# A change to a kernel

A Trainium2 kernel in raw Bass. Each change is traced through the code before it is run; then its result is given, and at the end why.

## The inputs

From the reference program:

~~~python
kernel_name = 'mk_xattn_ffn_d2_seqx_r8_66b887'
~~~

The reference program's inputs, by name, type and shape:

~~~text
x: float32 [4, 256, 512]
ctx_4096: float32 [4, 1601, 512]
L0_xattn_Wq: float32 [512, 512]
L0_xattn_bq: float32 [512]
L0_xattn_Wk: float32 [512, 512]
L0_xattn_bk: float32 [512]
L0_ffn_w_up: float32 [2048, 512]
L0_ffn_w_down: float32 [512, 2048]
L1_xattn_Wq: float32 [512, 4096]
L1_xattn_Wk: float32 [512, 512]
L1_xattn_Wv: float32 [512, 512]
L1_xattn_Wo: float32 [4096, 512]
L1_ffn_base_W: float32 [512, 512]
L1_ffn_gate_W: float32 [28, 512]
L1_ffn_lora_A: float32 [28, 8, 512]
L1_ffn_lora_B: float32 [28, 512, 8]
~~~

## The kernel

This version passes the check below. Parts that the changes do not touch are left out, as marked.

~~~python
import concourse.bass as bass
from concourse import mybir
from contextlib import ExitStack
import math
fp32 = mybir.dt.float32
fp16 = mybir.dt.float16
bf16 = mybir.dt.bfloat16
u32 = mybir.dt.uint32
ALU = mybir.AluOpType
ACT = mybir.ActivationFunctionType
AX = mybir.AxisListType
NB = 4
NTOK = 256
QT = NTOK // 128
NT = NB * QT
D = 512
DC = D // 128
NC = 1601
# ... lines 19 to 23 left out
KVH = 4
GRP = 8
HD = 128
NK = NTOK + NC
KT1 = -(-NK // 128)
NCP = NC + NC % 2
NKP = NTOK + NCP
# ... lines 31 to 34 left out
SX = 64.0
SW = 1024.0
SQ = 512.0
SP_ = 4096.0
def banks(n):
    return [(o, min(512, n - o)) for o in range(0, n, 512)]
CUT0 = banks(NC)
def mm3(nc, out, a, b, start, stop):
    nc.tensor.matmul(out, a[0], b[0], start=start, stop=False)
    nc.tensor.matmul(out, a[0], b[1], start=False, stop=False)
    return nc.tensor.matmul(out, a[1], b[0], start=False, stop=stop)
class Chain:
    def __init__(self, eng, sem, base=0):
        self.eng, self.sem, self.base, self.n = eng, sem, base, 0
    def __call__(self, ins):
        self.n += 1
        ins.then_inc(self.sem, 1)
        self.eng.wait_ge(self.sem, self.base + self.n)
# ... lines 53 to 58 left out
        last = row_moments(nc, K, n)
    chain(last)
    for n in range(NT):
        last = nc.vector.bn_aggr(mv[:, n, :], K["st"][:, n, :])
# ... lines 63 to 73 left out
def build(nc, x, ctx4, Wq0, bq0, Wk0, bk0, Wup, Wdn, Wq1, Wk1, Wv1, Wo1, baseW, gateW, loraA, loraB, out):
    k_scr = nc.dram_tensor("k_scr", (NB, KVH, 128, 2 * NCP), fp16, kind="Internal").ap()
    v_scr = nc.dram_tensor("v_scr", (NB, KVH, 128, KT0 * 2 * HD), fp16, kind="Internal").ap()
# ... lines 77 to 81 left out
        ps = keep.enter_context(nc.psum_tensor("ps", [128, 8, 512], fp32))
        K = {
            "id32": sbk("id32", [128, 128], fp32),
            "id16": sbk("id16", [128, 128], fp16),
            "x": sbk("x_all", [128, NT, D], fp32),
            "wk": sbk("wk_split", [128, 2, DC, 512], fp16),
            "wv": sbk("wv_split", [128, 2, DC, 512], fp16),
# ... lines 89 to 114 left out
def prepare(nc, ps, K, M, x, ctx4, Wq0, bq0, Wk0, bk0, Wk1, Wv1):
    with ExitStack() as c:
        def sb(name, shape, dt):
            return c.enter_context(nc.sbuf_tensor(name, shape, dt))
        def sem(name):
            return c.enter_context(nc.semaphore(name))
# ... lines 121 to 200 left out
def attention0(nc, ps, K, M, ctx4, Wq1, Wo1, Wup, Wdn, k_scr, v_scr, wq_scr, wo_scr):
    with ExitStack() as c:
        def sb(name, shape, dt):
            return c.enter_context(nc.sbuf_tensor(name, shape, dt))
        def sem(name):
            return c.enter_context(nc.semaphore("a_" + name))
# ... lines 207 to 210 left out
        pT = sb("probT0", [128, 2, KT0, 128], fp16)
# ... lines 212 to 216 left out
        qT = sb("qT0", [128, 2, DC, NTOK], fp16)
# ... lines 218 to 222 left out
        mx = sb("mx0", [128, QT, 8], fp32)
        rs = sb("rs0", [128, QT, 4], fp32)
# ... lines 225 to 239 left out
        NP = 16
# ... lines 241 to 246 left out
        xln_ready, chain_s = sem("xln_ready"), sem("chain")
        q_hi, q_lo = sem("q_hi"), sem("q_lo")
        s_ready, s_free, bias_ready = sem("s_ready"), sem("s_free"), sem("bias_ready")
# ... lines 250 to 306 left out
        def _(act):
# ... lines 308 to 313 left out
            def natural_hi(kt):
                nc.scalar.activation(nat[0:rows(kt), 0, kt, :], raw[0:rows(kt), kt, :], ACT.Copy,
                                     scale=SX).then_inc(nat_hi, 1)
# ... lines 317 to 322 left out
            def weights_hi(b, i):
                if i:
                    store_piece(b, i - 1)
                if i + 1 < NP:
                    load_piece(b, i + 1)
                act.wait_ge(w_loaded[i % 2], 16 * (b * (NP // 2) + i // 2 + 1))
                act.wait_ge(w_stored[i % 2], 16 * (b * (NP // 2) + i // 2 + 1))
                nc.scalar.activation(wspl[:, i % 2, 0, :], wraw[:, i % 2, :], ACT.Copy, scale=SW).then_inc(w_hi, 1)
            def exps(b, q, some):
                if some[0] == 0:
                    act.wait_ge(bias_ready, b * QT + q + 1)
                for j in some:
                    o, w = CUT0[j]
                    nc.scalar.activation(prob[:, o:o + w], ps[:, j, 0:w], ACT.Exp, bias=mx[:, q, 6:7],
                                         scale=1.0 / (SQ * SX), accum_out=rs[:, q, j:j + 1]).then_inc(s_free, 1)
            def keys_hi(b, h, some=range(4)):
                if some[0] == 0:
                    act.wait_ge(k_stored[h % 2], 16 * (2 * b + h // 2 + 1))
                for j in some:
                    o, w = CUT0[j]
                    act.wait_ge(p_ready, p_at(b, "k", h, j))
                    nc.scalar.activation(kst[:, h % 2, 0, o:o + w], pbank(pj["k", h, j])[:, 0:w], ACT.Copy,
                                         scale=1.0 / SW).then_inc(p_hi, 1)
# ... lines 346 to 359 left out
            with act.Fori(0, NB) as b:
# ... lines 361 to 370 left out
                for q in range(QT):
                    act.wait_ge(t_ready, t_at(b, "ln", q))
                    nc.scalar.activation(xT[:, 0, :, q * 128:(q + 1) * 128],
                                         tbank(tj["ln", q]).rearrange("p (c n) -> p c n", c=DC), ACT.Copy,
                                         scale=SX).then_inc(t_hi, 1)
                keys_hi(b, 0)
                for i in range(DC):
                    n = pj["q", i]
                    act.wait_ge(p_ready, p_at(b, "q", i))
                    nc.scalar.activation(q32[:, i, :], pbank(n)[:, 0:NTOK], ACT.Identity, bias=M["qb"][:, i:i + 1],
                                         scale=SQ / math.sqrt(D) / (SX * SW)).then_inc(p_free[n % 2], 1)
# ... lines 382 to 404 left out
        def _(dve):
            def lo(dst, src, scale, hi, done):
                nc.vector.scalar_tensor_tensor(dst, src, scale, hi, ALU.mult, ALU.subtract).then_inc(done, 1)
            def bias(b, q, h, chain):
# ... lines 409 to 433 left out
            def weights_lo(b, i):
                dve.wait_ge(w_hi, b * NP + i + 1)
                lo(wspl[:, i % 2, 1, :], wraw[:, i % 2, :], SW, wspl[:, i % 2, 0, :], w_lo)
# ... lines 437 to 445 left out
            def row_sum(b, q, chain):
                dve.wait_ge(s_free, 4 * (b * QT + q + 1) + 4)
                chain(nc.vector.reduce_sum(mx[:, q, 7:8], rs[:, q, :], AX.X))
                chain(nc.vector.reciprocal(mx[:, q, 7:8], mx[:, q, 7:8]))
                chain(nc.vector.tensor_scalar(mx[:, q, 7:8], mx[:, q, 7:8], 1.0 / (SP_ * SX), None, ALU.mult))
# ... lines 451 to 523 left out
        def _(pe):
# ... lines 525 to 536 left out
            def scores(b, q, some=range(4)):
                for j in some:
                    o, w = CUT0[j]
                    pe.wait_ge(s_free, 4 * (b * QT + q) + j + 1)
                    for i in range(DC):
                        last = mm3(nc, ps[:, j, 0:w], [qT[:, s, i, q * 128:(q + 1) * 128] for s in range(2)],
                                   [ctT[:, s, i, o:o + w] for s in range(2)], i == 0, i == DC - 1)
                if j == 3:
                    last.then_inc(s_ready, 1)
            def keys(b, h):
# ... lines 547 to 552 left out
            def turn(b, q, groups):
                for g in groups:
                    if g == 0:
                        pe.wait_ge(s_free, 4 * (b * QT + q + 1) + 4)
                    out = t_take(b, "p", q, g)
                    for kt in range(4 * g, min(4 * g + 4, KT0)):
                        o = (kt - 4 * g) * 128
                        last = nc.tensor.transpose(out[0:rows(kt), o:o + 128], prob[:, kt * 128:kt * 128 + rows(kt)],
                                                   K["id32"][:, :])
                    last.then_inc(t_ready, 1)
            def attend(b, q):
                out = p_take(b, "pv", q)
                n = tj["p", q, NG - 1]
                pe.wait_ge(t_free[n % 2], b * (TJ // 2) + n // 2 + 2)
                n = tj["p", q, NG - 2]
                pe.wait_ge(t_free[n % 2], b * (TJ // 2) + n // 2 + 2)
                for kt in range(KT0):
                    r = rows(kt)
                    last = mm3(nc, out, [pT[0:r, s, kt, :] for s in range(2)], [nat[0:r, s, kt, :] for s in range(2)],
                               kt == 0, kt == KT0 - 1)
                last.then_inc(p_ready, 1)
# ... lines 574 to 629 left out
def ffn0(nc, ps, K, Wup, Wdn):
    with ExitStack() as c:
        def sb(name, shape, dt):
            return c.enter_context(nc.sbuf_tensor(name, shape, dt))
        def sem(name):
            return c.enter_context(nc.semaphore("f_" + name))
# ... lines 636 to 643 left out
        with ExitStack() as w:
# ... lines 645 to 714 left out
            def _(act):
                n = 0
                for t in range(NWT):
                    for i in range(DC):
                        act.wait_ge(tr_s, n + 1)
                        nc.scalar.activation(upT[:, i, t * 512:(t + 1) * 512], ps[:, n % 4, 0:256].bitcast(bf16),
                                             ACT.Copy, scale=-1.0).then_inc(ev_s, 1)
                        n += 1
                for t in range(NWT):
                    for i in range(FC // 4):
                        act.wait_ge(tr_s, n + 1)
                        nc.scalar.activation(dnT[:, 4 * i:4 * i + 4, t * 128:(t + 1) * 128],
                                             ps[:, n % 4, 0:256].bitcast(bf16).rearrange("p (f n) -> p f n", f=4),
                                             ACT.Copy, scale=-1.0).then_inc(ev_s, 1)
# ... lines 729 to 737 left out
        unit = sb("unit", [128, QT], fp32)
        sh = sb("shf", [128, QT, 4], fp32)
        (chain_s, xq_ready, xt_ready, xt_done, up_ready, relu_done,
         hb_ready, ht_ready, ht_done, dn_ready, dn_done, unit_ready) = (sem(n) for n in (
# ... lines 742 to 747 left out
        def _(pe):
            pe.sem_inc(xt_done, 1)
            pe.sem_inc(dn_done, 1)
            pe.sem_inc(ht_done, 2)
            pe.sem_inc(relu_done, 4)
# ... lines 753 to 796 left out
        def _(act):
            def tokens(n, q):
                act.wait_ge(xt_ready, n + 1)
                nc.scalar.activation(xqT[:, q].rearrange("p c n -> p (c n)"), ps[:, 6, 0:256].bitcast(bf16),
                                     ACT.Copy).then_inc(xt_done, 1)
            def relu(n, q):
                act.wait_ge(unit_ready, n + 1)
                for j in range(4):
                    act.wait_ge(up_ready, 4 * n + j + 1)
                    nc.scalar.activation(hr[:, q, j * 512:(j + 1) * 512], ps[:, j, :], ACT.Relu,
                                         scale=unit[:, q:q + 1]).then_inc(relu_done, 1)
            def hidden(n):
                for g in range(4):
                    act.wait_ge(ht_ready, 4 * n + g + 1)
                    nc.scalar.activation(hT[:, 4 * g:4 * g + 4, :].rearrange("p t n -> p (t n)"),
                                         ps[:, 4 + g % 2, 0:256].bitcast(bf16), ACT.Copy).then_inc(ht_done, 1)
# ... lines 813 to 827 left out
        def _(dve):
# ... lines 829 to 833 left out
            def quantised_tokens(b, chain):
# ... lines 835 to 840 left out
                for q in range(QT):
# ... lines 842 to 847 left out
                    chain(nc.vector.tensor_scalar(xln[:, q, :], xln[:, q, :], sx[:, q, 1:2], MAGIC, ALU.mult, ALU.add))
                    nc.vector.tensor_scalar(xq[:, q, :], xln[:, q, :], MAGIC, 127.0, ALU.subtract,
                                            ALU.min).then_inc(xq_ready, 1)
            def quantised_hidden(n, q, chain, first=False):
                if not first:
# ... lines 853 to 855 left out
                chain(nc.vector.tensor_tensor_reduce(out=hq[:, :], in0=hr[:, q, :], in1=hr[:, q, :], scale=1.0, scalar=0.0,
                                                     op0=ALU.mult, op1=ALU.max, accum_out=sh[:, q, 0:1]))
                chain(nc.vector.tensor_scalar(sh[:, q, 0:1], sh[:, q, 0:1], sh[:, q, 3:4], None, ALU.max))
                chain(nc.vector.reciprocal(sh[:, q, 1:2], sh[:, q, 0:1]))
                chain(nc.vector.tensor_scalar(sh[:, q, 1:2], sh[:, q, 1:2], 127.0, None, ALU.mult))
                nc.vector.tensor_scalar(sh[:, q, 2:3], sh[:, q, 0:1], tot[:, 1, 1:2], 1.0 / 127.0, ALU.mult, ALU.mult)
                chain(nc.vector.tensor_scalar(hq[:, :], hq[:, :], sh[:, q, 1:2], MAGIC, ALU.mult, ALU.add))
                nc.vector.tensor_scalar(hb[:, q, :], hq[:, :], MAGIC, 127.0, ALU.subtract, ALU.min).then_inc(hb_ready, 1)
            def result(n, q):
                dve.wait_ge(dn_ready, n + 1)
                nc.vector.scalar_tensor_tensor(xs(n), ps[:, 7, :], sh[:, q, 2:3], xs(n), ALU.mult,
                                               ALU.add).then_inc(dn_done, 1)
            def body(b, more):
                chain = Chain(dve, chain_s, b * CHF + CHX + CHH)
                if more:
                    quantised_tokens(b + 1, chain)
                quantised_hidden(b * QT + 1, 1, chain)
                if more:
                    unit_of(1)
                result(b * QT, 0)
                if more:
                    quantised_hidden(b * QT + 2, 0, chain)
                result(b * QT + 1, 1)
                assert chain.n == (CHF if more else CHH), chain.n
            chain = Chain(dve, chain_s)
            quantised_tokens(0, chain)
            unit_of(1)
            quantised_hidden(0, 0, chain, first=True)
            with dve.Fori(0, NB - 1) as b:
                body(b, True)
            body(NB - 1, False)
# ... lines 887 to 900 stand in the diff
        def sem(name):
            return c.enter_context(nc.semaphore("c_" + name))
# ... lines 903 to 910 stand in the diff
            sp.dma_start(wq[:, :, :, :, :].rearrange("p i c s n -> p (i c) (s n)"),
                         wq_scr[bass.ds(kv, 1)].rearrange("a i p n -> p (a i) n")).then_inc(wq_loaded, 16)
        def load_wo(sp, kv):
            sp.dma_start(wo[:, :, :, :].rearrange("p i s n -> p i (s n)"),
                         wo_scr[bass.ds(kv, 1)].rearrange("a i p n -> p (a i) n")).then_inc(wo_loaded, 16)
        def load_keys(sp, kv, b):
            sp.dma_start(kb[:, b % 2, :, NTOK:NKP],
# ... lines 918 to 924 stand in the diff
            load_keys(sp, 0, 0)
            load_values(sp, 0, 0)
# ... lines 927 to 959 stand in the diff
                    rest(i * 2 + e, e, True)
            rest(NU - 2, 0, True)
# ... lines 962 to 1125 stand in the diff
                nc.vector.scalar_tensor_tensor(xs, ps[:, WB + q, :], 1.0 / (SX * SW), xs, ALU.mult,
# ... lines 1127 to 1203 stand in the diff
            def query(u, h):
                tok = tokens(u)
# ... lines 1206 to 1259 stand in the diff
                    if h == 0:
                        pe.wait_ge(wo_taken, u * QT + q + 1)
                    last = mm3(nc, ps[:, WB + q, :], [oT[:, h % 2, s, q * 128:(q + 1) * 128] for s in range(2)],
                               [wo[:, h, s, :] for s in range(2)], h == 0, h == GRP - 1)
                    if h == GRP - 1:
                        last.then_inc(wo_ready, 1)
            def step(u, e, h, lags, more):
                G = u * GRP + h
                pe.wait_ge(q_lo, G + 1)
                if h == 0:
# ... lines 1270 to 1344 stand in the diff
            return c.enter_context(nc.sbuf_tensor(name + tag, shape, dt))
        def sem(name):
            return c.enter_context(nc.semaphore(tag + "n_" + name))
        xln = sb("xlnn", [128, NT, D], fp32)
        stats = stats_tiles(sb, "n")
        mv, ve, yh = stats
        var_ready, pow_ready, chain_s, xln_ready, t_ready, t_hi, t_lo = (
            sem(n) for n in ("var_ready", "pow_ready", "chain", "xln_ready", "t_ready", "t_hi", "t_lo"))
        block = c.enter_context(nc.Block())
        @block.sync
        def _(sp):
            loads(sp)
        @block.gpsimd
        def _(pool):
            pool.wait_ge(var_ready, 1)
            nc.gpsimd.tensor_tensor(yh[:, 0, :], ve[:, :], K["mhalf"][:, :], ALU.pow).then_inc(pow_ready, 1)
        @block.vector
        def _(dve):
            def low(n):
                dve.wait_ge(t_hi, n + 1)
                nc.vector.scalar_tensor_tensor(xT[:, 1, :, n * 128:(n + 1) * 128],
                                               ps[:, n % 4, :].rearrange("p (c n) -> p c n", c=DC), scale,
                                               xT[:, 0, :, n * 128:(n + 1) * 128], ALU.mult,
                                               ALU.subtract).then_inc(t_lo, 1)
            layer_norm_stats(nc, dve, Chain(dve, chain_s), K, stats, var_ready, pow_ready, range(NT))
            for n in range(NT):
                nc.vector.tensor_scalar(xln[:, n, :], K["x"][:, n, :], mv[:, n, 0:1], yh[:, 2, n:n + 1],
                                        ALU.subtract, ALU.mult).then_inc(xln_ready, 1)
                if n >= 3:
                    low(n - 3)
            for n in range(NT - 3, NT):
                low(n)
        @block.tensor
        def _(pe):
            for n in range(NT):
# ... lines 1380 to 1382 left out
                for i in range(DC):
                    last = nc.tensor.transpose(ps[:, n % 4, i * 128:(i + 1) * 128],
                                               xln[:, n, i * 128:(i + 1) * 128], K["id32"][:, :])
                last.then_inc(t_ready, 1)
        @block.scalar
        def _(act):
            for n in range(NT):
                act.wait_ge(t_ready, n + 1)
                nc.scalar.activation(xT[:, 0, :, n * 128:(n + 1) * 128],
                                     ps[:, n % 4, :].rearrange("p (c n) -> p c n", c=DC), ACT.Copy,
                                     scale=scale).then_inc(t_hi, 1)
def ffn1(nc, ps, K, baseW, gateW, loraA, loraB, out):
    GA = NE + NR
    HR = NR // 2
    with ExitStack() as c:
        def sb(name, shape, dt):
            return c.enter_context(nc.sbuf_tensor(name, shape, dt))
        def sem(name):
            return c.enter_context(nc.semaphore("d_" + name))
# ... lines 1402 to 1418 left out
        loaded = [sem(f"loaded{i}") for i in range(4)]
# ... lines 1420 to 1428 left out
        (iota_s, w_ready, w_hi, w_lo, ga_ready, ga_free, top_s, ex_ready, hg_ready, ht_ready, ht_hi, ht_lo,
         y_ready, y_free, chain_s) = (sem(n) for n in (
             "iota", "w_ready", "w_hi", "w_lo", "ga_ready", "ga_free", "top", "ex_ready", "hg_ready",
             "ht_ready", "ht_hi", "ht_lo", "y_ready", "y_free", "chain"))
        stored = [sem(f"stored{i}") for i in range(2)]
# ... lines 1434 to 1467 left out
                    nc.tensor.transpose(o[:, 0:NE], graw[:, i * 128:(i + 1) * 128], K["id32"][0:NE, 0:NE])
# ... lines 1469 to 1514 left out
        def _(act):
            for n, (dst, w, r) in enumerate(prep):
                act.wait_ge(w_ready, n + 1)
                nc.scalar.activation(dst[0], ps[0:r, n % 4, 0:w], ACT.Copy, scale=SW).then_inc(w_hi, 1)
            def exp_gap(n):
                act.wait_ge(top_s, n + 1)
                nc.scalar.activation(tf[:, n % 2, 3:4], tf[:, n % 2, 2:3], ACT.Exp).then_inc(ex_ready, 1)
            exp_gap(0)
            for n in range(NT):
                act.wait_ge(ht_ready, n + 1)
                nc.scalar.activation(hgT[:, n % 2, 0], ps[0:HR, n % 2, 0:256].rearrange("p (r n) -> p r n", r=2),
                                     ACT.Copy, scale=SX).then_inc(ht_hi, 1)
# ... lines 1527 to 1594 left out
~~~

## The check

Each version is built for the chip and then run in the instruction-level simulator with its race detector on. The run must end, and the outputs must be finite and agree with the reference within bounds. A version can fail by a data race, a semaphore race, a deadlock, NaN or inf, wrong values, a read of memory that it has not written, or a refusal by the build. The simulator fills memory that was never written with NaN and refuses most reads of bytes that still belong to an earlier tile.

## Change 1, to the kernel above

~~~diff
--- before.py
+++ after.py
@@ -887,14 +887,12 @@
 def attention1(nc, ps, K, k_scr, v_scr, wq_scr, wo_scr):
     NKA = KT1 * 128
     LAST = NK - (KT1 - 1) * 128
-    CHK = [(k, min(4, KT1 - k)) for k in range(0, KT1, 4)]
-    NCK = len(CHK)
+    CUT1 = banks(NK)
+    HALF = [(0, 1024), (1024, NK - 1024)]
     NU = KVH * NB
-    PAIR = [(k, min(2, KT1 - k)) for k in range(0, KT1, 2)]
-    NP = len(PAIR)
-    OB, WB = 4, 6
-    VW = 2 * HD + 2
-    OW = HD + 2
+    PV0 = 8
+    LEAD = 4
+    OB, QB, WB = 4, 5, 6
     with ExitStack() as c:
         def sb(name, shape, dt):
             return c.enter_context(nc.sbuf_tensor(name, shape, dt))
@@ -903,8 +901,8 @@
         xT = sb("xT1", [128, 2, DC, NB * NTOK], fp16)
         wq = sb("wq_s", [128, DC, 2, 2, 512], fp16)
         wo = sb("wo_s", [128, GRP, 2, 512], fp16)
-        kb = sb("keys", [128, 2, 2, NKA], fp16)
-        vb = sb("values", [128, 2, KT1, VW], fp16)
+        kb = sb("keys", [128, 2, 2, NKP], fp16)
+        vb = sb("values", [128, 2, KT1, 2 * HD], fp16)
         wq_loaded, wo_loaded = sem("wq_loaded"), sem("wo_loaded")
         k_loaded, v_loaded = [sem(f"k_loaded{e}") for e in range(2)], [sem(f"v_loaded{e}") for e in range(2)]
         def load_wq(sp, kv):
@@ -918,7 +916,7 @@
                          k_scr[b, bass.ds(kv, 1)].rearrange("h p (s n) -> p (h s) n", s=2)
                          ).then_inc(k_loaded[b % 2], 16)
         def load_values(sp, kv, b):
-            sp.dma_start(vb[:, b % 2, QT:KT1, 0:2 * HD], v_scr[b, bass.ds(kv, 1)].rearrange(
+            sp.dma_start(vb[:, b % 2, QT:KT1, :], v_scr[b, bass.ds(kv, 1)].rearrange(
                 "h p (t n) -> p (h t) n", t=KT0)).then_inc(v_loaded[b % 2], 16)
         def first_loads(sp):
             load_wq(sp, 0)
@@ -927,33 +925,25 @@
             load_wo(sp, 0)
         layer_norm_turned(nc, ps, K, xT, SX, "c", first_loads)
         qT = sb("qT1", [128, 2, 2, NTOK], fp16)
-        s32 = sb("scores", [128, 2, KT1, NTOK], fp32)
-        pT = sb("probT1", [128, 2, 2, KT1, NTOK], fp16)
-        acc = sb("acc", [128, 4, NTOK], fp32)
-        rm = sb("row_max", [128, NTOK], fp32)
-        mcol = sb("max_col", [128, QT], fp32)
-        mrow = sb("max_row", [128, NTOK], fp32)
-        rs = sb("rs1", [128, QT], fp32)
-        o32 = sb("o32", [128, QT, HD], fp32)
+        sc = sb("weights32", [128, QT, NK], fp32)
+        hl = sb("weights16", [128, QT, 2, NKA], fp16)
+        pT = sb("weightsT", [128, 2, 2 * KT1, NTOK], fp16)
+        mx = sb("row_max", [128, QT, 3], fp32)
+        rs = sb("row_sum", [128, QT, 4], fp32)
         oT = sb("oT", [128, 2, 2, NTOK], fp16)
-        lnp = sb("ln_p", [128, 1], fp32)
-        s_ready, s_copied, sub_done, e_done, h_done, lo_done = (
-            sem(n) for n in ("s_ready", "s_copied", "sub_done", "e_done", "h_done", "lo_done"))
-        q_ready, q_hi, q_lo, rm_ready, mt_ready, mc_ready, mb_ready, mb_done = (
-            sem(n) for n in ("q_ready", "q_hi", "q_lo", "rm_ready", "mt_ready", "mc_ready", "mb_ready", "mb_done"))
-        pv_done, o_done, ot_ready, ot_hi, ot_lo, chain_s = (
-            sem(n) for n in ("pv_done", "o_done", "ot_ready", "ot_hi", "ot_lo", "chain"))
-        l_ready, l_hi, l_lo, wo_ready, wo_taken, consts = (
-            sem(n) for n in ("l_ready", "l_hi", "l_lo", "wo_ready", "wo_taken", "consts"))
+        s_ready, nb_ready, e_done, r_ready, h_done, lo_done = (
+            sem(n) for n in ("s_ready", "nb_ready", "e_done", "r_ready", "h_done", "lo_done"))
+        t_done = [sem(f"t_done{q}") for q in range(QT)]
+        q_ready, q_hi, q_lo, l_ready, l_hi, l_lo = (
+            sem(n) for n in ("q_ready", "q_hi", "q_lo", "l_ready", "l_hi", "l_lo"))
+        pv_done, ot_hi, ot_lo, wo_ready, wo_taken, consts, chain_s = (
+            sem(n) for n in ("pv_done", "ot_hi", "ot_lo", "wo_ready", "wo_taken", "consts", "chain"))
         block = c.enter_context(nc.Block())
-        small = [ps[:, 3, 0:NTOK], ps[:, 5, 0:NTOK]]
-        def scores_of(j):
-            return ps[:, j % 3, 0:PAIR[j][1] * NTOK]
-        def tiles(t, k, n):
-            return t[:, k:k + n, :].rearrange("p t n -> p (t n)")
-        def chunk(t, g):
-            return tiles(t, *CHK[g])
-        def units(eng, first, rest):
+        small = ps[:, QB, 0:NTOK]
+        turned = ps[:, OB, 0:NTOK]
+        def scores_half(f):
+            return ps[:, 2 * f:2 * f + 2, :].rearrange("p b n -> p (b n)")[:, 0:HALF[f][1]]
+        def units(first, rest, eng):
             first()
             with eng.Fori(0, NU // 2 - 1) as i:
                 for e in range(2):
@@ -962,164 +952,121 @@
             rest(NU - 1, 1, False)
         @block.sync
         def _(sp):
-            def keys_and_values(u, kv, b):
-                sp.wait_ge(s_ready, u * (GRP * NP) + 1)
-                load_keys(sp, kv, b)
-                sp.wait_ge(pv_done, u * GRP + 2)
-                load_values(sp, kv, b)
-            with sp.Fori(0, KVH - 1) as kv:
-                for b in range(NB - 1):
-                    keys_and_values(kv * NB + b, kv, b + 1)
-                u = kv * NB + (NB - 1)
-                keys_and_values(u, kv + 1, 0)
-                sp.wait_ge(q_ready, (u + 1) * GRP)
-                load_wq(sp, kv + 1)
-                sp.wait_ge(wo_ready, (u + 1) * QT)
-                load_wo(sp, kv + 1)
-            for b in range(NB - 1):
-                keys_and_values((KVH - 1) * NB + b, KVH - 1, b + 1)
+            def turn(u, h, q):
+                G = u * GRP + h
+                sp.wait_ge(lo_done, G * QT + q + 3)
+                sp.wait_ge(pv_done, G + 1)
+                sp.dma_start_transpose(pT[:, h % 2, :, q * 128:(q + 1) * 128],
+                                       hl[:, q].rearrange("p s n -> p (s n)")).then_inc(t_done[q], 16)
+            def unit(kv, b, following):
+                u = kv * NB + b
+                for h in range(GRP):
+                    for q in range(QT):
+                        turn(u, h, q)
+                        if (h, q) == (1, 1) and b == 0 and kv:
+                            sp.wait_ge(wo_ready, u * QT)
+                            load_wo(sp, kv)
+                        if following is None:
+                            continue
+                        if (h, q) == (0, 0):
+                            sp.wait_ge(s_ready, u * (GRP * QT * 2) + 1)
+                            load_keys(sp, *following)
+                        if (h, q) == (2, 0):
+                            sp.wait_ge(pv_done, u * GRP + 2)
+                            load_values(sp, *following)
+                        if (h, q) == (5, 0) and b == NB - 1:
+                            sp.wait_ge(q_ready, (u + 1) * GRP)
+                            load_wq(sp, kv + 1)
+            for u in range(NU):
+                kv, b = u // NB, u % NB
+                following = ((u + 1) // NB, (u + 1) % NB) if u + 1 < NU else None
+                unit(kv, b, following)
         @block.gpsimd
         def _(pool):
-            nc.gpsimd.memset(kb[:, :, :, NKP:NKA], 0.0).then_inc(consts, 1)
-            nc.gpsimd.memset(vb[:, :, :, 2 * HD:VW], 1.0).then_inc(consts, 1)
-            nc.gpsimd.memset(lnp[:, :], math.log(SP_)).then_inc(consts, 1)
-            with pool.Fori(0, NU) as u:
-                for h in range(GRP):
-                    for g in range(NCK):
-                        pool.wait_ge(h_done, (u * GRP + h) * NCK + g + 1)
-                        nc.gpsimd.tensor_tensor(chunk(pT[:, h % 2, 1], g), chunk(s32[:, h % 2], g),
-                                                chunk(pT[:, h % 2, 0], g), ALU.subtract).then_inc(lo_done, 1)
+            nc.gpsimd.memset(hl[:, :, :, NK:NKA], 0.0).then_inc(consts, 1)
         @block.scalar
         def _(act):
             def query(G, h):
                 act.wait_ge(q_ready, G + 1)
-                nc.scalar.activation(qT[:, h % 2, 0, :], small[1], ACT.Copy,
+                nc.scalar.activation(qT[:, h % 2, 0, :], small, ACT.Copy,
                                      scale=SQ / math.sqrt(HD) / (SX * SW)).then_inc(q_hi, 1)
             def latent_keys(u, e):
                 act.wait_ge(l_ready, 2 * u + 1)
-                nc.scalar.activation(kb[:, e, 0, 0:NTOK], small[0], ACT.Copy,
-                                     scale=1.0 / SW).then_inc(l_hi, 1)
+                nc.scalar.activation(kb[:, e, 0, 0:NTOK], small, ACT.Copy, scale=1.0 / SW).then_inc(l_hi, 1)
             def latent_values(u, e):
                 act.wait_ge(l_ready, 2 * u + 2)
-                nc.scalar.activation(vb[:, e, 0:QT, HD:2 * HD], small[0].rearrange("p (t n) -> p t n", t=QT), ACT.Copy,
+                nc.scalar.activation(vb[:, e, 0:QT, HD:2 * HD], small.rearrange("p (t n) -> p t n", t=QT), ACT.Copy,
                                      scale=1.0 / SW).then_inc(l_hi, 1)
-            def copy(G, h, g):
-                for j in (2 * g, 2 * g + 1):
-                    act.wait_ge(s_ready, G * NP + j + 2)
-                    if j % 2 == 0:
-                        act.wait_ge(lo_done, G * NCK + g + 1)
-                    nc.scalar.activation(tiles(s32[:, h % 2], *PAIR[j]), scores_of(j), ACT.Copy).then_inc(s_copied, 1)
-            def exp(G, h, g):
-                act.wait_ge(sub_done, G * NCK + g + 1)
-                nc.scalar.activation(chunk(s32[:, h % 2], g), chunk(s32[:, h % 2], g), ACT.Exp, bias=lnp[:, 0:1],
-                                     scale=1.0 / (SQ * SX)).then_inc(e_done, 1)
-            def hi(G, h, g):
-                act.wait_ge(e_done, G * NCK + g + 1)
-                if g == 0:
-                    act.wait_ge(pv_done, G + 1)
-                nc.scalar.activation(chunk(pT[:, h % 2, 0], g), chunk(s32[:, h % 2], g), ACT.Copy).then_inc(h_done, 1)
+            def exps(G, q):
+                act.wait_ge(nb_ready, G * QT + q + 1)
+                act.wait_ge(lo_done, G * QT + q + 1)
+                for f, (o, w) in enumerate(HALF):
+                    nc.scalar.activation(sc[:, q, o:o + w], scores_half(f), ACT.Exp, bias=mx[:, q, 2:3],
+                                         scale=1.0 / (SQ * SX), accum_out=rs[:, q, f:f + 1]).then_inc(e_done, 1)
+            def weights_hi(G, q):
+                act.wait_ge(r_ready, G * QT + q + 1)
+                act.wait_ge(t_done[q], (G + 1) * 16)
+                nc.scalar.activation(hl[:, q, 0, 0:NK], sc[:, q, :], ACT.Copy, scale=rs[:, q, 3:4]).then_inc(h_done, 1)
             def turned_out(G, h):
-                act.wait_ge(ot_ready, G + 1)
-                nc.scalar.activation(oT[:, h % 2, 0, :], small[0], ACT.Copy).then_inc(ot_hi, 1)
-            def maxima(G):
-                act.wait_ge(mb_ready, G + 1)
-                nc.scalar.activation(mrow[:, :], small[1], ACT.Copy).then_inc(mb_done, 1)
+                act.wait_ge(pv_done, G + 3)
+                nc.scalar.activation(oT[:, h % 2, 0, :], turned, ACT.Copy, scale=1.0 / SP_).then_inc(ot_hi, 1)
             def step(u, e, h, lags, more):
                 G = u * GRP + h
-                copy(G, h, 0)
-                if lags >= 1:
-                    maxima(G - 1)
+                exps(G, 0)
+                if h < GRP - 1 or more:
+                    query(G + 1, h + 1)
+                weights_hi(G, 0)
+                exps(G, 1)
                 if lags >= 2:
-                    hi(G - 2, h - 2, 3)
-                if lags >= 1:
-                    exp(G - 1, h - 1, 0)
-                copy(G, h, 1)
-                if lags >= 1:
-                    exp(G - 1, h - 1, 1)
-                    hi(G - 1, h - 1, 0)
-                copy(G, h, 2)
+                    turned_out(G - 2, h)
+                if h == GRP - 3 and more:
+                    latent_keys(u + 1, 1 - e)
                 if h == GRP - 2 and more:
-                    latent_keys(u + 1, 1 - e)
-                if h == GRP - 1 and more:
                     latent_values(u + 1, 1 - e)
-                if lags >= 1:
-                    exp(G - 1, h - 1, 2)
-                copy(G, h, 3)
-                if lags >= 1:
-                    hi(G - 1, h - 1, 1)
-                    exp(G - 1, h - 1, 3)
-                    hi(G - 1, h - 1, 2)
-                if lags >= 2:
-                    turned_out(G - 2, h - 2)
-                if h < GRP - 2 or more:
-                    query(G + 2, h)
-            def finish(G, h):
-                hi(G - 1, h - 1, 3)
-                maxima(G)
-                for g in range(NCK):
-                    exp(G, h, g)
-                    hi(G, h, g)
-                turned_out(G - 1, h - 1)
-                turned_out(G, h)
+                weights_hi(G, 1)
             def first():
-                act.wait_ge(consts, 3)
+                act.wait_ge(consts, 1)
                 latent_keys(0, 0)
+                latent_values(0, 0)
                 query(0, 0)
-                latent_values(0, 0)
-                query(1, 1)
-                for h in range(3):
+                for h in range(LEAD):
                     step(0, 0, h, h, True)
             def rest(u, e, more):
-                for h in range(3, GRP):
-                    step(u, e, h, 3, more)
-                for h in range(3 if more else 0):
-                    step(u + 1, 1 - e, h, 3, True)
-            units(act, first, rest)
-            finish(NU * GRP - 1, GRP - 1)
+                for h in range(LEAD, GRP):
+                    step(u, e, h, LEAD, more)
+                for h in range(LEAD if more else 0):
+                    step(u + 1, 1 - e, h, LEAD, True)
+            units(first, rest, act)
+            G = NU * GRP
+            turned_out(G - 2, GRP - 2)
+            turned_out(G - 1, GRP - 1)
         @block.vector
         def _(dve):
-            CHN = 3 + 1
             def low(dst, src, scale, hi, wait, n, done):
                 dve.wait_ge(wait, n)
                 nc.vector.scalar_tensor_tensor(dst, src, scale, hi, ALU.mult, ALU.subtract).then_inc(done, 1)
             def query(G, h):
-                low(qT[:, h % 2, 1, :], small[1], SQ / math.sqrt(HD) / (SX * SW), qT[:, h % 2, 0, :], q_hi, G + 1, q_lo)
+                low(qT[:, h % 2, 1, :], small, SQ / math.sqrt(HD) / (SX * SW), qT[:, h % 2, 0, :], q_hi, G + 1, q_lo)
             def latent_keys(u, e):
-                low(kb[:, e, 1, 0:NTOK], small[0], 1.0 / SW, kb[:, e, 0, 0:NTOK], l_hi, 2 * u + 1, l_lo)
+                low(kb[:, e, 1, 0:NTOK], small, 1.0 / SW, kb[:, e, 0, 0:NTOK], l_hi, 2 * u + 1, l_lo)
             def latent_values(u, e):
-                low(vb[:, e, 0:QT, 0:HD], small[0].rearrange("p (t n) -> p t n", t=QT), 1.0 / SW, vb[:, e, 0:QT, HD:2 * HD],
+                low(vb[:, e, 0:QT, 0:HD], small.rearrange("p (t n) -> p t n", t=QT), 1.0 / SW, vb[:, e, 0:QT, HD:2 * HD],
                     l_hi, 2 * u + 2, l_lo)
             def turned_out(G, h):
-                low(oT[:, h % 2, 1, :], small[0], 1.0, oT[:, h % 2, 0, :], ot_hi, G + 1, ot_lo)
-            flat = acc[:, :, :].rearrange("p t n -> p (t n)")
-            def largest(G, h, g, chain):
-                sc = s32[:, h % 2]
-                dve.wait_ge(s_copied, G * NP + 2 * g + 4)
-                if g < NCK - 1:
-                    chain(nc.vector.tensor_tensor(flat, chunk(sc, 0) if g == 1 else flat, chunk(sc, g), ALU.max))
-                else:
-                    nc.vector.tensor_tensor(acc[:, 0:2, :], acc[:, 0:2, :], sc[:, KT1 - 3:KT1 - 1, :], ALU.max)
-                    chain(nc.vector.tensor_tensor(acc[0:LAST, 2, :], acc[0:LAST, 2, :], sc[0:LAST, KT1 - 1, :], ALU.max))
-            def partition_maxima():
-                nc.vector.tensor_reduce(rm[:, :], acc[:, :, :].rearrange("p t n -> p n t"), AX.X,
-                                        ALU.max).then_inc(rm_ready, 1)
-            def maxima(G):
-                dve.wait_ge(mt_ready, G + 1)
-                nc.vector.tensor_reduce(mcol[:, :], small[0].rearrange("p (q n) -> p q n", q=QT), AX.X,
-                                        ALU.max).then_inc(mc_ready, 1)
-            def sub(G, h, g):
-                t = s32[:, h % 2, CHK[g][0]:CHK[g][0] + CHK[g][1], :]
-                m = mrow[:, :].rearrange("p (a n) -> p a n", a=1).to_broadcast([128, CHK[g][1], NTOK])
-                if g == 0:
-                    dve.wait_ge(mb_done, G + 1)
-                nc.vector.tensor_tensor(t, t, m, ALU.subtract).then_inc(sub_done, 1)
-            def normalise(G, chain):
-                dve.wait_ge(pv_done, G + 3)
-                o = ps[:, OB, 0:QT * OW].rearrange("p (q n) -> p q n", q=QT)
-                chain(nc.vector.reciprocal(rs[:, :], o[:, :, HD]))
-                nc.vector.tensor_tensor(o32[:, :, :], o[:, :, 0:HD],
-                                        rs[:, :].rearrange("p (q a) -> p q a", a=1).to_broadcast([128, QT, HD]),
-                                        ALU.mult).then_inc(o_done, 1)
+                low(oT[:, h % 2, 1, :], turned, 1.0 / SP_, oT[:, h % 2, 0, :], ot_hi, G + 1, ot_lo)
+            def maxima(G, q, chain):
+                for f in range(2):
+                    dve.wait_ge(s_ready, (G * QT + q) * 2 + f + 1)
+                    last = nc.vector.reduce_max(mx[:, q, f:f + 1], scores_half(f), AX.X)
+                chain(last)
+                nc.vector.tensor_scalar(mx[:, q, 2:3], mx[:, q, 0:1], mx[:, q, 1:2], -1.0 / (SQ * SX), ALU.max,
+                                        ALU.mult).then_inc(nb_ready, 1)
+            def row_sum(G, q, chain):
+                dve.wait_ge(e_done, (G * QT + q) * 2 + 4)
+                chain(nc.vector.tensor_scalar(rs[:, q, 2:3], rs[:, q, 0:1], rs[:, q, 1:2], 1.0 / SP_, ALU.add, ALU.mult))
+                nc.vector.reciprocal(rs[:, q, 3:4], rs[:, q, 2:3]).then_inc(r_ready, 1)
+            def weights_lo(t, q):
+                low(hl[:, q, 1, 0:NK], sc[:, q, :], rs[:, q, 3:4], hl[:, q, 0, 0:NK], h_done, t + 1, lo_done)
             def output(u, q):
                 dve.wait_ge(wo_ready, u * QT + q + 1)
                 xs = K["x"][:, bass.ds(u % NB * QT + q, 1), :].rearrange("p a d -> p (a d)")
@@ -1127,77 +1074,66 @@
                                                ALU.add).then_inc(wo_taken, 1)
             def step(u, e, h, lags, more):
                 G = u * GRP + h
-                chain = Chain(dve, chain_s, G * CHN - min(lags, 2))
+                chain = Chain(dve, chain_s, G * QT * 2)
+                maxima(G, 0, chain)
                 if lags >= 1:
-                    maxima(G - 1)
-                    sub(G - 1, h - 1, 0)
-                    sub(G - 1, h - 1, 1)
-                largest(G, h, 1, chain)
-                if lags >= 1:
-                    sub(G - 1, h - 1, 2)
-                    sub(G - 1, h - 1, 3)
-                largest(G, h, 2, chain)
+                    weights_lo(G * QT - 1, 1)
+                row_sum(G, 0, chain)
+                if h < GRP - 1 or more:
+                    query(G + 1, h + 1)
+                if h == 3 and lags >= LEAD:
+                    output(u - 1, 1)
+                maxima(G, 1, chain)
+                weights_lo(G * QT, 0)
+                row_sum(G, 1, chain)
+                if lags >= 2:
+                    turned_out(G - 2, h)
+                if h == GRP - 3 and more:
+                    latent_keys(u + 1, 1 - e)
                 if h == GRP - 2 and more:
-                    latent_keys(u + 1, 1 - e)
-                if h == GRP - 1 and more:
                     latent_values(u + 1, 1 - e)
-                if lags >= 2:
-                    normalise(G - 2, chain)
-                largest(G, h, 3, chain)
-                partition_maxima()
-                if h == 2 and lags >= 3:
+                if h == 2 and lags >= LEAD:
                     output(u - 1, 0)
-                if lags >= 2:
-                    turned_out(G - 2, h - 2)
-                if h < GRP - 2 or more:
-                    query(G + 2, h)
-                if h == 2 and lags >= 3:
-                    output(u - 1, 1)
             def first():
                 latent_keys(0, 0)
+                latent_values(0, 0)
                 query(0, 0)
-                latent_values(0, 0)
-                query(1, 1)
-                for h in range(3):
+                for h in range(LEAD):
                     step(0, 0, h, h, True)
             def rest(u, e, more):
-                for h in range(3, GRP):
-                    step(u, e, h, 3, more)
-                for h in range(3 if more else 0):
-                    step(u + 1, 1 - e, h, 3, True)
-            units(dve, first, rest)
+                for h in range(LEAD, GRP):
+                    step(u, e, h, LEAD, more)
+                for h in range(LEAD if more else 0):
+                    step(u + 1, 1 - e, h, LEAD, True)
+            units(first, rest, dve)
             G = NU * GRP
-            chain = Chain(dve, chain_s, G * CHN - 2)
-            maxima(G - 1)
-            for g in range(NCK):
-                sub(G - 1, GRP - 1, g)
+            weights_lo(G * QT - 1, 1)
             for n in (2, 1):
-                normalise(G - n, chain)
                 turned_out(G - n, GRP - n)
             for q in range(QT):
                 output(NU - 1, q)
         @block.tensor
         def _(pe):
-            pe.sem_inc(s_ready, 1)
-            pe.sem_inc(s_copied, 2)
-            pe.sem_inc(lo_done, 2 * NCK)
+            pe.sem_inc(e_done, 2)
+            pe.sem_inc(lo_done, 2)
             pe.sem_inc(pv_done, 2)
-            pe.sem_inc(o_done, 1)
-            pe.sem_inc(ot_lo, 2)
+            pe.sem_inc(ot_lo, 1)
             pe.sem_inc(wo_taken, QT)
+            for s in t_done:
+                pe.sem_inc(s, 16)
             def tokens(u):
                 return [xT[:, s, :, bass.ds(u % NB * NTOK, NTOK)] for s in range(2)]
             def latent_keys(u):
                 kv, tok = u // NB, tokens(u)
                 for i in range(DC):
-                    last = mm3(nc, small[0], [K["wk"][:, s, i, bass.ds(kv * HD, HD)] for s in range(2)],
+                    last = mm3(nc, small, [K["wk"][:, s, i, bass.ds(kv * HD, HD)] for s in range(2)],
                                [tok[s][:, i, :] for s in range(2)], i == 0, i == DC - 1)
                 last.then_inc(l_ready, 1)
             def latent_values(u):
                 kv = u // NB
                 for q in range(QT):
                     for i in range(DC):
-                        last = mm3(nc, small[0][:, q * 128:(q + 1) * 128],
+                        last = mm3(nc, small[:, q * 128:(q + 1) * 128],
                                    [xT[:, s, i, bass.ds(u % NB * NTOK + q * 128, 128)] for s in range(2)],
                                    [K["wv"][:, s, i, bass.ds(kv * HD, HD)] for s in range(2)], i == 0, i == DC - 1)
                 last.then_inc(l_ready, 1)
@@ -1206,54 +1142,30 @@
                 if h == 0:
                     pe.wait_ge(wq_loaded, (u // NB + 1) * 16)
                 for i in range(DC):
-                    last = mm3(nc, small[1], [wq[:, i, h // 4, s, h % 4 * HD:(h % 4 + 1) * HD] for s in range(2)],
+                    last = mm3(nc, small, [wq[:, i, h // 4, s, h % 4 * HD:(h % 4 + 1) * HD] for s in range(2)],
                                [tok[s][:, i, :] for s in range(2)], i == 0, i == DC - 1)
                 last.then_inc(q_ready, 1)
-            def scores(u, e, h, j):
-                n = (u * GRP + h) * NP + j
-                pe.wait_ge(s_copied, n + 1 if j < 2 else n)
-                k0, w = PAIR[j]
-                for kt in range(k0, k0 + w):
-                    last = mm3(nc, scores_of(j)[:, (kt - k0) * NTOK:(kt - k0 + 1) * NTOK],
-                               [kb[:, e, s, kt * 128:(kt + 1) * 128] for s in range(2)],
-                               [qT[:, h % 2, s, :] for s in range(2)], True, True)
-                last.then_inc(s_ready, 1)
-            def attend(G, e, h, g):
-                pe.wait_ge(lo_done, (G + 2) * NCK + g + 1)
-                if g == 0:
-                    pe.wait_ge(o_done, G + 1)
-                k0, n = CHK[g]
-                for kt in range(k0, k0 + n):
+            def scores(u, e, h, q):
+                for f in range(2):
+                    pe.wait_ge(e_done, ((u * GRP + h) * QT + q) * 2 + f + 1)
+                    for j in (2 * f, 2 * f + 1):
+                        o, w = CUT1[j]
+                        last = mm3(nc, ps[:, j, 0:w], [qT[:, h % 2, s, q * 128:(q + 1) * 128] for s in range(2)],
+                                   [kb[:, e, s, o:o + w] for s in range(2)], True, True)
+                    last.then_inc(s_ready, 1)
+            def attend(G, e, h, tiles):
+                for kt in tiles:
+                    if kt == 0:
+                        for q in range(QT):
+                            pe.wait_ge(t_done[q], (G + 2) * 16)
+                        pe.wait_ge(ot_lo, G + 1)
                     r = 128 if kt < KT1 - 1 else LAST
-                    for q in range(QT):
-                        o = ps[:, OB, q * OW:(q + 1) * OW]
-                        p = [pT[0:r, h % 2, s, kt, q * 128:(q + 1) * 128] for s in range(2)]
-                        nc.tensor.matmul(o, p[0], vb[0:r, e, kt, HD:VW], start=(kt == 0 and q == 0), stop=False)
-                        nc.tensor.matmul(o[:, 0:HD], p[0], vb[0:r, e, kt, 0:HD], start=False, stop=False)
-                        last = nc.tensor.matmul(o, p[1], vb[0:r, e, kt, HD:VW], start=False, stop=(kt == KT1 - 1 and q == QT - 1))
-                if g == NCK - 1:
+                    v = [vb[0:r, e, kt, HD:2 * HD], vb[0:r, e, kt, 0:HD]]
+                    last = mm3(nc, turned, v, [pT[0:r, h % 2, s * KT1 + kt, :] for s in range(2)], kt == 0, kt == KT1 - 1)
+                if kt == KT1 - 1:
                     last.then_inc(pv_done, 1)
-            def turn_maxima(G):
-                pe.wait_ge(rm_ready, G + 1)
-                pe.wait_ge(ot_lo, G + 1)
-                for q in range(QT):
-                    last = nc.tensor.transpose(small[0][:, q * 128:(q + 1) * 128], rm[:, q * 128:(q + 1) * 128],
-                                               K["id32"][:, :])
-                last.then_inc(mt_ready, 1)
-            def spread_maxima(G):
-                pe.wait_ge(mc_ready, G + 1)
-                for q in range(QT):
-                    last = nc.tensor.transpose(small[1][:, q * 128:(q + 1) * 128],
-                                               mcol[:, q:q + 1].to_broadcast([128, 128]), K["id32"][:, :])
-                last.then_inc(mb_ready, 1)
-            def turn_out(G):
-                pe.wait_ge(o_done, G + 2)
-                pe.wait_ge(mc_ready, G + 2)
-                for q in range(QT):
-                    last = nc.tensor.transpose(small[0][:, q * 128:(q + 1) * 128], o32[:, q, :], K["id32"][:, :])
-                last.then_inc(ot_ready, 1)
             def project(u, h):
-                pe.wait_ge(ot_lo, u * GRP + h + 3)
+                pe.wait_ge(ot_lo, u * GRP + h + 2)
                 if h == 0:
                     pe.wait_ge(wo_loaded, (u // NB + 1) * 16)
                 for q in range(QT):
@@ -1270,75 +1182,49 @@
                     pe.wait_ge(l_lo, 2 * u + 1)
                     pe.wait_ge(k_loaded[e], (u // 2 + 1) * 16)
                 scores(u, e, h, 0)
-                if lags >= 1:
-                    turn_maxima(G - 1)
+                if h < GRP - 1 or more:
+                    if h == GRP - 2 and more:
+                        pe.wait_ge(l_lo, 2 * u + 3)
+                    if h == GRP - 1:
+                        pe.wait_ge(l_lo, 2 * u + 4)
+                    query(u if h < GRP - 1 else u + 1, (h + 1) % GRP)
+                behind = e if h >= 2 else 1 - e
+                if lags >= 2:
+                    if h == 2:
+                        pe.wait_ge(l_lo, 2 * u + 2)
+                        pe.wait_ge(v_loaded[e], (u // 2 + 1) * 16)
+                    attend(G - 2, behind, (h - 2) % GRP, range(PV0))
                 scores(u, e, h, 1)
-                if lags >= 1:
-                    if h < GRP - 1 or more:
-                        pe.wait_ge(q_lo, G + 2)
-                    spread_maxima(G - 1)
-                for g in range(NCK):
-                    if g:
-                        scores(u, e, h, 2 * g)
-                        scores(u, e, h, 2 * g + 1)
-                    if lags >= 2:
-                        if h == 2 and g == 0:
-                            pe.wait_ge(l_lo, 2 * u + 2)
-                            pe.wait_ge(v_loaded[e], (u // 2 + 1) * 16)
-                        attend(G - 2, e if h >= 2 else 1 - e, h - 2, g)
-                    if g == 1 and h >= GRP - 2 and more:
-                        pe.wait_ge(mc_ready, G)
-                        if h == GRP - 2:
-                            latent_keys(u + 1)
-                        else:
-                            latent_values(u + 1)
+                if lags >= 2:
+                    attend(G - 2, behind, (h - 2) % GRP, range(PV0, KT1))
+                if h in (GRP - 3, GRP - 2) and more:
+                    pe.wait_ge(q_lo, G + 2)
+                    if h == GRP - 3:
+                        latent_keys(u + 1)
+                    else:
+                        latent_values(u + 1)
                 if lags >= 3:
                     project(u if h >= 3 else u - 1, (h - 3) % GRP)
-                if h == GRP - 2 and more:
-                    pe.wait_ge(l_lo, 2 * u + 3)
-                if h == GRP - 1 and more:
-                    pe.wait_ge(l_lo, 2 * u + 4)
-                if lags >= 2:
-                    turn_out(G - 2)
-                if h < GRP - 2 or more:
-                    if lags >= 1:
-                        pe.wait_ge(mb_done, G)
-                    else:
-                        pe.wait_ge(q_lo, 2)
-                    query(u if h < GRP - 2 else u + 1, (h + 2) % GRP)
             def first():
-                pe.wait_ge(consts, 3)
+                pe.wait_ge(consts, 1)
                 latent_keys(0)
-                query(0, 0)
                 pe.wait_ge(l_lo, 1)
                 latent_values(0)
-                pe.wait_ge(q_lo, 1)
-                query(0, 1)
                 pe.wait_ge(l_lo, 2)
-                for h in range(3):
+                query(0, 0)
+                for h in range(LEAD):
                     step(0, 0, h, h, True)
             def rest(u, e, more):
-                for h in range(3, GRP):
-                    step(u, e, h, 3, more)
-                for h in range(3 if more else 0):
-                    step(u + 1, 1 - e, h, 3, True)
-            units(pe, first, rest)
-            G = NU * GRP - 1
-            turn_maxima(G)
-            spread_maxima(G)
-            for g in range(NCK):
-                attend(G - 1, 1, GRP - 2, g)
+                for h in range(LEAD, GRP):
+                    step(u, e, h, LEAD, more)
+                for h in range(LEAD if more else 0):
+                    step(u + 1, 1 - e, h, LEAD, True)
+            units(first, rest, pe)
+            G = NU * GRP
             project(NU - 1, GRP - 3)
-            turn_out(G - 1)
-            for g in range(NCK):
-                attend(G, 1, GRP - 1, g)
-            project(NU - 1, GRP - 2)
-            pe.wait_ge(ot_lo, G + 2)
-            pe.wait_ge(o_done, G + 2)
-            for q in range(QT):
-                last = nc.tensor.transpose(small[0][:, q * 128:(q + 1) * 128], o32[:, q, :], K["id32"][:, :])
-            last.then_inc(ot_ready, 1)
-            project(NU - 1, GRP - 1)
+            for n in (2, 1):
+                attend(G - n, 1, GRP - n, range(KT1))
+                project(NU - 1, GRP - n)
 def layer_norm_turned(nc, ps, K, xT, scale, tag, loads):
     with ExitStack() as c:
         def sb(name, shape, dt):
~~~

### Trace

1. Hunks in order.
   - Constants: `CHK/PAIR/VW/OW` go; `CUT1`, `HALF`, `PV0=8`, `LEAD=4`, `OB,QB,WB=4,5,6` come.
   - `kb` has rows of NKP, `vb` rows of 2*HD; `load_values` fills the whole row.
   - New tiles `sc`, `hl`, `pT`, `mx`, `rs`; new semaphores `nb_ready`, `r_ready`, `t_done[q]`.
   - PSUM: banks 0-3 scores, 4 `turned`, 5 `small`, 6-7 projection.
   - SP: unrolled, transposes by DMA, and reloads keys, values, wq, wo. Pool: one memset of the `hl` tail.
   - ACT, DVE, PE: new steps, preludes and tails.

2. Numbers. NK=1857, KT1=15, NKA=1920, LAST=65, NCP=1602, NKP=1858. `CUT1` is (0,512),(512,512),(1024,512),(1536,321); `HALF` is (0,1024),(1024,833). The last key slice ends at 1857, inside 1858. `scores_half(1)` is 833 columns of banks 2-3, exactly the 512+321 written. Each matmul stays in one bank. A single read over two banks is allowed by the Trainium skill's advanced engine details.

3. Space. `sc` 14856, `hl` 15360, `pT` 30720 bytes per partition replace `s32` 30720, `pT` 61440 and `acc` 4096. The total shrinks.

4. Scores against readers. `scores` waits `e_done >= (G*2+q)*2+f+1`, with 2 added at the start. G=0,q=0 needs 1, then 2: met. G=0,q=1,f=0 needs 3, so the first half's exp at q=0 is done. G=127,q=1,f=1 needs 512 = 2+510, the matching half at q=0. The DVE maxima precede that exp through `nb_ready`. No bank in 0-3 is rewritten under a reader, and the other half lies in other banks.

5. `sc`, `mx`, `rs`. `exps` waits `lo_done >= 2G+q+1`; with 2 preset, that is 2G+q-1 completed lows, ending with (G-1,q), the last reader of `sc[:,q]`. `row_sum` waits `e_done >= (2G+q)*2+4` = 2 preset plus both halves. Does a new accumulator write meet the old row_sum? `weights_hi` waited on `r_ready` before the next `exps`: closed. Is `mx[:,q,2:3]` rewritten under an exp? `s_ready` for the next G follows those exps. Each step makes 4 chain calls; base `G*QT*2` agrees. The chained wait covers both same-engine reads of a fresh [P,1] value.

6. `hl` and the transpose. `weights_hi` waits `t_done[q] >= (G+1)*16`: preset 16 plus G transposes, so (G-1,q) is out. `weights_lo(t)` waits `h_done >= t+1`. SP waits `lo_done >= 2G+q+3` = 2 preset plus lows through t=2G+q. Is the pad 1857..1919 written before the DMA reads it? Pool memsets all four blocks, ACT waits `consts` before its first work, and ACT→DVE→SP carries it. The layout `s n` gives tile s*15+kt, which `attend` reads as `s * KT1 + kt`.

7. Is the DMA legal? It is issued from SP, SBUF to SBUF, fp16, 128 partitions; the q offsets are 7680 and 256 bytes, multiples of 32. These fit the Trainium skill's DMA transpose constraints. `sc` takes 14856 bytes, not a multiple of 32, so the base of `hl` depends on the allocator's rounding, which is not printed. The builder's handling of the [128,30,128] destination is also not printed. All transposes come from one issuing engine, so no second transposing stream exists here.

8. `t_done[q]` mixes a PE preset with DMA increments. The Trainium skill's DMA page wants a DMA semaphore at 0 at first use. Can a partial count be mistaken? The first transpose needs `lo_done >= 3`, which follows ACT's wait `t_done[0] >= 16`, met only by the preset. For q=1 the same holds. Later, transpose G+1 of one q requires `weights_hi(G+1,q)`, which waited for transpose G. One DMA per semaphore is in flight, and every wait is for a full multiple.

9. `pT` and `turned`. `turn` waits `pv_done >= G+1`: preset 2 plus G-1 attends, through G-2, the same slot's last reader. `attend(G)` waits `t_done[q] >= (G+2)*16` = preset plus G+1 transposes. `ot_lo >= G+1` means low output G-1 is done before bank 4 restarts. The first 8 tiles and last 7 cover 0..14; tile 14 uses 65 rows of both operands. Only the last call increments `pv_done`.

10. `oT`. ACT overwrites slot G%2 for output G after `pv_done >= G+3`. PE ran `project` for G-2 at the end of step G+1, before `attend(G)` in step G+2. `project` waits `ot_lo` for preset 1 plus G+1 lows. Closed.

11. Bank 5. PE waits `q_lo >= G+1`, then writes query G+1. At h=5 latent keys follow `q_lo >= G+2`; at h=6 the query waits `l_lo >= 2u+3`, then latent values follow `q_lo >= G+2`; at h=7 the query waits `l_lo >= 2u+4`. ACT and DVE take the same order, and `first` uses keys, values, query on all three. `qT` slot reuse follows scores of G-1 in PE order.

12. Key and value reloads. Keys for u+1 go out after `s_ready >= 32u+1`, so unit u-1 has left its slot. Values wait `pv_done >= 8u+2`, all attends before unit u. Latent parts are separate columns or tiles. `k_loaded` and `v_loaded` count u//2+1 loads per slot.

13. Can SP stall the ring? After turn (u,1,1), u=4, it waits `wo_ready >= 8`, given at the end of PE step (4,2). That step needs transposes of (4,0), plus exps of (4,2) at q=0; ACT's next hi needs turn (4,1,0). All are already issued. After turn (3,5,0) it waits `q_ready >= 32`, given by the query in step (3,6). This needs exps of (3,5) at q=1 and the latent keys, neither needing turn (3,5,1). ACT stops later at `weights_hi(5,1)` only for turn (4,1). No cycle. The wq reload then precedes the query in step (3,7).

14. Projection outputs. `project(u,0)` waits `wo_taken >= 2u+q+1`, preset 2, hence output (u-1,q). DVE drains q=0 at h=2 and q=1 at h=3, before PE needs them at the end of step h=3. LEAD=4 makes `first` skip both, correctly for u=0.

15. Tails. In-loop attends end at G=125 and projections at 124. The tail projects 125, then attends and projects 126 and 127. ACT and DVE turn 126 and 127, DVE finishes low 255, and outputs 15 follow. Counts balance.

16. Values. Exponentials times SP_/sum are split hi and lo, values carry SX, `turned` times 1/SP_ restores SX, and output divides by SX*SW. `v` takes hi from HD:2HD and lo from 0:HD, matching `latent_values`. The maximum is negated and scaled by 1/(SQ*SX), matching the exp. Finite and consistent. ACT `Copy` with a [P,1] scale fits the engine's stated affine.

17. Weighing. No printed ordering, range or scale fails. The riskiest new access is the SP transpose reading `hl` and writing `pT`; `sp.wait_ge(lo_done, G * QT + q + 3)` with `sp.wait_ge(pv_done, G + 1)` closes it. What remains is the builder's acceptance of the transpose operands. The forecast is a pass.

Verdict before the run: it passes the check (chance of passing: 77 in 100).

### Result

The version passed the check. It also gave the right result on a Trainium2 chip.

## Why change 1 passed

A near version failed with a data race:

~~~text
PsumBankConflict: PSUM bank conflict (core 0): PE WRITE(ps) and the earlier DVE READ(ps) both use PSUM bank 7, partitions 0-31, and nothing orders them: the earlier instruction is DVE instruction #814 and engine PE is only synchronized with DVE instructions through #809.
[cut]
~~~

From that version to this one (the hunks that bear on the fault; 5 others are left out):

~~~diff
--- before.py
+++ after.py
@@ -892,4 +892,5 @@
     NU = KVH * NB
     PV0 = 8
+    LEAD = 4
     OB, QB, WB = 4, 5, 6
     with ExitStack() as c:
@@ -1087,5 +1082,5 @@
                 if h < GRP - 1 or more:
                     query(G + 1, h + 1)
-                if h == 3 and lags >= 3 and not (isinstance(u, int) and u == 0):
+                if h == 3 and lags >= LEAD:
                     output(u - 1, 1)
                 maxima(G, 1, chain)
@@ -1098,5 +1093,5 @@
                 if h == GRP - 2 and more:
                     latent_values(u + 1, 1 - e)
-                if h == 2 and lags >= 3:
+                if h == 2 and lags >= LEAD:
                     output(u - 1, 0)
             def first():
@@ -1104,11 +1099,11 @@
                 latent_values(0, 0)
                 query(0, 0)
-                for h in range(3):
+                for h in range(LEAD):
                     step(0, 0, h, h, True)
             def rest(u, e, more):
-                for h in range(3, GRP):
-                    step(u, e, h, 3, more)
-                for h in range(3 if more else 0):
-                    step(u + 1, 1 - e, h, 3, True)
+                for h in range(LEAD, GRP):
+                    step(u, e, h, LEAD, more)
+                for h in range(LEAD if more else 0):
+                    step(u + 1, 1 - e, h, LEAD, True)
             units(first, rest, dve)
             G = NU * GRP
~~~

The easiest place to break was the bank 6-7 handshake between `project` and `output`. PE presets `wo_taken` to `QT`, so each increment must stand for one real drained output.

The near version ran step h=3 inside `rest`. There the loop passes `i * 2 + e`, an expression, so `not (isinstance(u, int) and u == 0)` stays true. On the first trip, i=0 and e=0, `output(u - 1, 1)` runs for unit -1. Its wait is `wo_ready >= 0`, which orders nothing. It reads bank 7 while `project(0, 0)` for q=1 needs only `wo_taken >= 2`, already met by the preset.

The message fits: PE write, DVE read, bank 7. In DVE step h=3, PE is ordered only through the `nb_ready` instruction of `maxima(G, 0)`. Then come `weights_lo`, two `row_sum` instructions, the query low and the output. That is five later, which equals #809 to #814 if waits carry no number; this pairing is likely.

`LEAD = 4` moves unit 0's step h=3 into `first` with lags 3. Both `lags >= LEAD` tests are false there, and true in every later unit. The deciding rule comes from the code, and the bank rule from the message.

The trace in hindsight. The forecast was right. Step 14 decided it: `wo_taken` with preset 2 means output (u-1,q) is drained, and LEAD=4 makes `first` skip both outputs for u=0. That is exactly the near version's fault. One figure is false: step 3 gives the old `pT` 61440 bytes per partition, but `[128, 2, 2, KT1, NTOK]` in fp16 is 2*2*15*256*2 = 30720. The tiles it names go from 65536 to 60936 bytes, so its conclusion that the total shrinks still holds. The counts of steps 4, 5, 8, 9, 13 and 14 recompute as stated. Step 7 rested on left-out parts, the allocator's rounding and the builder's treatment of the transpose destination. The accepted build and the right result on the chip settle both for this kernel.

To carry over. When a software-pipelined loop peels its prologue, check that each guard for the missing previous unit is decided by a build-time value for the first trip, since an `isinstance(u, int)` test does not see unit 0 when it comes as a loop expression. Then count the semaphore's preset against real increments only.
